# Three-layer graph recommender kernel in raw Bass: PSUM bank layout of the sparse and dense phases, and a compact DRAM copy of the node features for the gathers

A Trainium2 kernel in raw Bass, reviewed for correctness before it was run.

## The reference

~~~python
import numpy as np
import jax
import jax.numpy as jnp
def _softmax(x, axis=-1):
    return jax.nn.softmax(x, axis=axis)
def _gelu(x):
    return jax.nn.gelu(x, approximate=True)
def _silu(x):
    return jax.nn.silu(x)
def _sigmoid(x):
    return jax.nn.sigmoid(x)
def _layernorm(x, axis=-1, eps=1e-05):
    m = jnp.mean(x, axis=axis, keepdims=True)
    v = jnp.var(x, axis=axis, keepdims=True)
    return (x - m) / jnp.sqrt(v + eps)
def _scatter_add(tgt, idx, src, axis=0):
    return tgt.at[idx].add(src)
def _segment_sum(src, seg, n):
    return jax.ops.segment_sum(src, seg, n)
kernel_name = 'mk_rec_standalone_d1_rec_r8_666160'
def setup_inputs(seed: int=0):
    np.random.seed(seed)
    _w = jnp.asarray
    def _rec_inputs():
        import jax
        import jax.numpy as jnp
        _rk = jax.random.key(seed)
        r_x_ids = jax.random.randint(jax.random.fold_in(_rk, 1), (12500,), 0, 12500, jnp.int32)
        return r_x_ids
    r_x_ids = _rec_inputs()
    def _L0_rec_setup():
        import jax, jax.numpy as jnp
        import numpy as np
        N = 12500
        E = 400000
        D = 128
        NEG_SLOPE = 0.2
        def _spmm(row, col, vals, x):
            msg = vals[:, None] * x[col]
            return jax.ops.segment_sum(msg, row, num_segments=N)
        def _layer(x_prev, row, col, vals, W_a, b_a, W_b, b_b):
            h = _spmm(row, col, vals, x_prev)
            z = (h + x_prev) @ W_a.T + b_a + h * x_prev @ W_b.T + b_b
            return jnp.where(z >= 0, z, NEG_SLOPE * z)
        key = jax.random.key(seed)
        ks = jax.random.split(key, 16)
        x_ids = jnp.arange(N, dtype=jnp.int64) if jax.config.jax_enable_x64 else jnp.arange(N, dtype=jnp.int32)
        row = jax.random.randint(ks[0], (E,), 0, N)
        col = jax.random.randint(ks[1], (E,), 0, N)
        vals = jax.random.uniform(ks[2], (E,), dtype=jnp.float32)
        def xavier(k, shape):
            fan_in, fan_out = (shape[1], shape[0])
            limit = float(np.sqrt(6.0 / (fan_in + fan_out)))
            return jax.random.uniform(k, shape, jnp.float32, -limit, limit)
        emb = xavier(ks[3], (N, D))
        inp = {'x_ids': x_ids, 'row': row, 'col': col, 'vals': vals, 'emb': emb}
        names = ['W1_1', 'W1_2', 'W2_1', 'W2_2', 'W3_1', 'W3_2']
        for i, nm in enumerate(names):
            inp[nm] = xavier(ks[4 + i], (D, D))
            inp['b' + nm[1:]] = jnp.zeros((D,), jnp.float32)
        return inp
    _L0_rec_all = _L0_rec_setup()
    _L0_rec_in = {k: v for k, v in _L0_rec_all.items() if k in ('row', 'col', 'vals', 'emb', 'W1_1', 'b1_1', 'W1_2', 'b1_2', 'W2_1', 'b2_1', 'W2_2', 'b2_2', 'W3_1', 'b3_1', 'W3_2', 'b3_2')}
    del _L0_rec_all
    return {'r_x_ids': r_x_ids, 'L0_rec_row': _L0_rec_in['row'], 'L0_rec_col': _L0_rec_in['col'], 'L0_rec_vals': _L0_rec_in['vals'], 'L0_rec_emb': _L0_rec_in['emb'], 'L0_rec_W1_1': _L0_rec_in['W1_1'], 'L0_rec_b1_1': _L0_rec_in['b1_1'], 'L0_rec_W1_2': _L0_rec_in['W1_2'], 'L0_rec_b1_2': _L0_rec_in['b1_2'], 'L0_rec_W2_1': _L0_rec_in['W2_1'], 'L0_rec_b2_1': _L0_rec_in['b2_1'], 'L0_rec_W2_2': _L0_rec_in['W2_2'], 'L0_rec_b2_2': _L0_rec_in['b2_2'], 'L0_rec_W3_1': _L0_rec_in['W3_1'], 'L0_rec_b3_1': _L0_rec_in['b3_1'], 'L0_rec_W3_2': _L0_rec_in['W3_2'], 'L0_rec_b3_2': _L0_rec_in['b3_2']}
def reference(r_x_ids, L0_rec_row, L0_rec_col, L0_rec_vals, L0_rec_emb, L0_rec_W1_1, L0_rec_b1_1, L0_rec_W1_2, L0_rec_b1_2, L0_rec_W2_1, L0_rec_b2_1, L0_rec_W2_2, L0_rec_b2_2, L0_rec_W3_1, L0_rec_b3_1, L0_rec_W3_2, L0_rec_b3_2):
    import jax
    import jax.numpy as jnp
    def _L0_rec_ref(x_ids, row, col, vals, emb, W1_1, b1_1, W1_2, b1_2, W2_1, b2_1, W2_2, b2_2, W3_1, b3_1, W3_2, b3_2):
        import jax, jax.numpy as jnp
        import numpy as np
        N = 12500
        E = 400000
        D = 128
        NEG_SLOPE = 0.2
        def _spmm(row, col, vals, x):
            msg = vals[:, None] * x[col]
            return jax.ops.segment_sum(msg, row, num_segments=N)
        def _layer(x_prev, row, col, vals, W_a, b_a, W_b, b_b):
            h = _spmm(row, col, vals, x_prev)
            z = (h + x_prev) @ W_a.T + b_a + h * x_prev @ W_b.T + b_b
            return jnp.where(z >= 0, z, NEG_SLOPE * z)
        x = emb[x_ids]
        x1 = _layer(x, row, col, vals, W1_1, b1_1, W1_2, b1_2)
        x2 = _layer(x1, row, col, vals, W2_1, b2_1, W2_2, b2_2)
        x3 = _layer(x2, row, col, vals, W3_1, b3_1, W3_2, b3_2)
        return jnp.concatenate((x, x1, x2, x3), axis=1)
    y = _L0_rec_ref(r_x_ids, L0_rec_row, L0_rec_col, L0_rec_vals, L0_rec_emb, L0_rec_W1_1, L0_rec_b1_1, L0_rec_W1_2, L0_rec_b1_2, L0_rec_W2_1, L0_rec_b2_1, L0_rec_W2_2, L0_rec_b2_2, L0_rec_W3_1, L0_rec_b3_1, L0_rec_W3_2, L0_rec_b3_2)
    return y
_drawn_inputs = setup_inputs
def setup_inputs(seed=0):
    import zlib
    import numpy as np
    out = dict(_drawn_inputs(seed))
    spreads = {'L0_rec_b1_1': (0.0, 0.1),
     'L0_rec_b1_2': (0.0, 0.1),
     'L0_rec_b2_1': (0.0, 0.1),
     'L0_rec_b2_2': (0.0, 0.1),
     'L0_rec_b3_1': (0.0, 2.0),
     'L0_rec_b3_2': (0.0, 2.0)}
    factors = {'L0_rec_W1_2': 64.0}
    for name, (base, spread) in spreads.items():
        noise = np.random.default_rng([zlib.crc32(name.encode()), seed]).standard_normal(out[name].shape)
        drawn = base * np.exp(spread * noise) if base else spread * noise
        out[name] = jnp.asarray(drawn.astype(out[name].dtype))
    for name, factor in factors.items():
        out[name] = (out[name] * factor).astype(out[name].dtype)
    return out
~~~

## The kernel before

This version failed with a data race:

~~~text
PsumBankConflict: PSUM bank conflict (core 0): PE WRITE(ps) and the earlier Activation READ(ps) both use PSUM bank 7, partitions 0-31, and nothing orders them: the earlier instruction is Activation instruction #1066 and engine PE is only synchronized with Activation instructions through #1063. Two engines may not access one 2048-byte PSUM bank within the same 32-partition quadrant at the same time, reads included and whether or not their bytes overlap (here partitions 0-127 on Activation and 0-127 on PE): the bank is one single-ported RAM per partition and the hardware does not arbitrate. On trn2 the NEFF runs to completion and NRT reports TRAINIUM_NC_ERROR_TYPE_PSUM_COLLISION (NRT_EXEC_COMPLETED_WITH_ERR, code 1004), a colliding read can return corrupted data and a colliding Activation or DVE write is mostly dropped; measured for every pairing of a PE write, an Activation read or write and a DVE read or write in one block, clean across quadrants and across banks. Order the two with a semaphore wait, or put them on different banks. (neuron-cc's scheduler fences such pairs, in a pass concourse does not run; Tile serializes the accesses to each PSUM bank.)
Prior Instruction I-1215 : ACT Activation wait:S[new_turned]>=R[Activation_tmp_1201] out=[dt.float32@xT_set:[[12500, 128], [1, 250]]] in=[dt.float32@ps_set+3584:[[4096, 128], [1, 250]], 0, 1, 0] func=ActivationFunctionType.Copy  update:S[xT_ready]++1
[cut]
~~~

~~~python
from contextlib import ExitStack
import concourse.bass as bass
from concourse import mybir
F32 = mybir.dt.float32
BF16 = mybir.dt.bfloat16
I32 = mybir.dt.int32
ALU = mybir.AluOpType
ACT = mybir.ActivationFunctionType
AX = mybir.AxisListType
P = 128
N = 12500
E = 400000
D = 128
LAYERS = 3
SLOPE = 0.2
DMA = 16
BLK = 250
NB = N // BLK
HALF = BLK // 2
COLS = E // P
GRP = 5
RING = 4
STEP = GRP * RING
TILES = -(-(COLS + NB) // STEP) * STEP
STEPS = TILES // STEP
GROUPS = TILES // GRP
LANES = 25
RANKS = COLS // LANES
BANKL = 10
SR = 5
SOUT = RANKS // SR
OHW = LANES * NB
TAB = -(-TILES // P) * P
XG = 4
XGROUPS = N // (HALF * XG)
XR = RING * GRP // XG
XOUT = XGROUPS // XR
ROUND = 12582912.0
def graph_layers(nc, ids, row, col, vals, emb, weights, biases, out):
    ctx = ExitStack()
    with ctx:
        def sb(name, shape, dt=F32):
            return ctx.enter_context(nc.sbuf_tensor(name, shape, dt))
        def sem(name):
            return ctx.enter_context(nc.semaphore(name))
        sorted_edges = nc.dram_tensor("sorted_edges", [P * TILES, 3], F32, kind="Internal").ap()
        tile_offsets = nc.dram_tensor("tile_offsets", [P, TAB // P], I32, kind="Internal").ap()
        hT = sb("hT", [P, N])
        xT = sb("xT", [P, N])
        recs = sb("recs", [P, TILES, 3])
        xg = sb("xg", [P, RING * GRP, D])
        sel = sb("sel", [P, 2 * GRP, BLK])
        oh_tab = sb("oh_tab", [P, TAB])
        ranked = sb("ranked", [P, OHW])
        idx = sb("idx", [P, RING * GRP], I32)
        addr = sb("addr", [P, SR, LANES], I32)
        place = sb("place", [P, 4, LANES])
        stage = sb("stage", [P, SR, LANES, 3])
        w_sb = sb("w_sb", [P, LAYERS, 2, D])
        bias = sb("bias", [1, 3, LAYERS, D])
        iota_w = sb("iota_w", [P, BLK])
        iota_b = sb("iota_b", [P, NB])
        iota_t = sb("iota_t", [P, TAB // P])
        layer_no = sb("layer_no", [P, LAYERS])
        ident = sb("ident", [P, P])
        ones_f = sb("ones_f", [1, P])
        ones_b = sb("ones_b", [P, P], BF16)
        zero_b = sb("zero_b", [P, P], BF16)
        before = sb("before", [P, P], BF16)
        after = sb("after", [P, P], BF16)
        ids_c = sb("ids_c", [N // HALF, HALF], I32)
        ids_f = sb("ids_f", [N // HALF, HALF])
        ids_t = sb("ids_t", [HALF, N // HALF])
        tot_b = sb("tot_b", [P, NB])
        n_tiles = sb("n_tiles", [P, NB])
        end_tile = sb("end_tile", [P, NB])
        tab_f = sb("tab_f", [P, TAB // P])
        tab_i = sb("tab_i", [P, TAB // P], I32)
        ps = ctx.enter_context(nc.psum_tensor("ps", [P, 8, 512], F32))
        flat = recs[:, :, :].rearrange("p t c -> p (t c)")
        raw_row = flat[:, 0:COLS].bitcast(I32)
        raw_col = flat[:, COLS:2 * COLS].bitcast(I32)
        raw_val = flat[:, 2 * COLS:3 * COLS]
        rloc = flat[:, 0:COLS]
        block_of = hT[:, 0:COLS]
        w_raw = hT[:, 4000:4000 + 6 * D].rearrange("p (w d) -> p w d", d=D)
        tot = hT[:, 5000:5000 + OHW].rearrange("p (b l) -> p b l", l=LANES)
        scan_a = hT[:, 6500:6500 + OHW].rearrange("p (b l) -> p b l", l=LANES)
        scan_b = hT[:, 8000:8000 + OHW].rearrange("p (b l) -> p b l", l=LANES)
        base = hT[:, 9500:9500 + OHW].rearrange("p (b l) -> p b l", l=LANES)
        base_l = hT[0:1, 11000:11000 + OHW]
        zeros = sel[:, :, :].rearrange("p s w -> p (s w)")
        ZW = TILES * 3 // 4
        assert ZW <= 2 * GRP * BLK
        oh = oh_tab[:, :].bitcast(BF16)[:, 0:SR * OHW].rearrange("p (r l b) -> p r l b", r=SR, b=NB)
        table = oh_tab[0:1, :].bitcast(I32)
        sumT = [sel[:, 0, :], sel[:, 1, :]]
        prodT = [sel[:, 2, :], sel[:, 3, :]]
        zero_blk = sel[:, 4, :]
        low = [xg[0:HALF, 0:2, :], xg[0:HALF, 2:4, :]]
        x_new = [xg[0:HALF, 4:6, :], xg[0:HALF, 6:8, :]]
        acc = ps[:, 0:3, :]
        part = [ps[:, k % GRP, BLK * (k // GRP):BLK * (k // GRP + 1)] for k in range(2 * GRP)]
        zps = [ps[0:HALF, 5, 0:2 * D].rearrange("p (h d) -> p h d", h=2),
               ps[0:HALF, 6, 0:2 * D].rearrange("p (h d) -> p h d", h=2)]
        tps = [ps[:, 7, 0:BLK], ps[:, 7, 256:256 + BLK]]
        LANE_BANKS = [(0, BANKL), (1, BANKL), (2, LANES - 2 * BANKL)]
        x_rows = out.rearrange("n (l d) -> (n l) d", d=D)
        const_ready = sem("const_ready")
        edges_in = sem("edges_in")
        ids_in = sem("ids_in")
        w_in = sem("w_in")
        zero_filled = sem("zero_filled")
        zeros_ready = sem("zeros_ready")
        dve_link = sem("dve_link")
        rank_link = sem("rank_link")
        counted = sem("counted")
        ids_float = sem("ids_float")
        ids_turned = sem("ids_turned")
        ids_ready = sem("ids_ready")
        w_turned = sem("w_turned")
        w_ready = sem("w_ready")
        rloc_ready = sem("rloc_ready")
        onehot_ready = sem("onehot_ready")
        hist_done = sem("hist_done")
        base_ready = sem("base_ready")
        onehot2_ready = sem("onehot2_ready")
        rank_ready = sem("rank_ready")
        rank_read = sem("rank_read")
        addr_ready = sem("addr_ready")
        stage_ready = sem("stage_ready")
        scattered = [sem(f"scattered{r}") for r in range(SR)]
        tab_ready = sem("tab_ready")
        tab_stored = sem("tab_stored")
        tab_in = sem("tab_in")
        recs_in = sem("recs_in")
        x0_idx = sem("x0_idx")
        x0_got = [sem(f"x0_got{q}") for q in range(XR)]
        x0_turned = sem("x0_turned")
        x0_kept = sem("x0_kept")
        x0_stored = [sem(f"x0_stored{q}") for q in range(XR)]
        idx_ready = sem("idx_ready")
        pool_groups = sem("pool_groups")
        gathered = [sem(f"gathered{g}") for g in range(RING)]
        sel_ready = sem("sel_ready")
        part_ready = sem("part_ready")
        part_added = sem("part_added")
        sum_ready = sem("sum_ready")
        prod_ready = sem("prod_ready")
        blk_zeroed = sem("blk_zeroed")
        zconst_ready = sem("zconst_ready")
        z_ready = sem("z_ready")
        low_ready = sem("low_ready")
        new_ready = sem("new_ready")
        new_turned = sem("new_turned")
        xT_ready = sem("xT_ready")
        stored = [sem(f"stored{q}") for q in range(2)]
        CONSTS = 11
        HISTCREDIT = SR
        READYCREDIT = RING
        ADDCREDIT = 2 * GRP
        block = ctx.enter_context(nc.Block())
        @block.gpsimd
        def _(pool):
            g = nc.gpsimd
            g.memset(ident[:, :], 0.0).then_inc(const_ready, 1)
            g.memset(ones_f[:, :], 1.0).then_inc(const_ready, 1)
            g.memset(ones_b[:, :], 1.0).then_inc(const_ready, 1)
            g.memset(zero_b[:, :], 0.0).then_inc(const_ready, 1)
            pool.wait_ge(const_ready, 4)
            g.affine_select(out=ident[:, :], in_=ident[:, :], compare_op=ALU.not_equal, fill=1.0,
                            base=0, pattern=[[-1, P]], channel_multiplier=1).then_inc(const_ready, 1)
            g.affine_select(out=before[:, :], in_=ones_b[:, :], compare_op=ALU.is_gt, fill=0.0,
                            base=0, pattern=[[1, P]], channel_multiplier=-1).then_inc(const_ready, 1)
            g.affine_select(out=after[:, :], in_=ones_b[:, :], compare_op=ALU.is_ge, fill=0.0,
                            base=0, pattern=[[-1, P]], channel_multiplier=1).then_inc(const_ready, 1)
            g.iota(iota_b[:, :], pattern=[[1, NB]], base=0, channel_multiplier=0,
                   allow_small_or_imprecise_dtypes=True).then_inc(const_ready, 1)
            g.iota(iota_w[:, :], pattern=[[1, BLK]], base=0, channel_multiplier=0,
                   allow_small_or_imprecise_dtypes=True).then_inc(const_ready, 1)
            g.iota(iota_t[:, :], pattern=[[1, TAB // P]], base=0, channel_multiplier=TAB // P,
                   allow_small_or_imprecise_dtypes=True).then_inc(const_ready, 1)
            g.iota(layer_no[:, :], pattern=[[1, LAYERS]], base=0, channel_multiplier=0,
                   allow_small_or_imprecise_dtypes=True).then_inc(const_ready, 1)
            pool.sem_inc(hist_done, HISTCREDIT)
            pool.sem_inc(x0_kept, 1)
            pool.sem_inc(part_ready, READYCREDIT)
            pool.sem_inc(part_added, ADDCREDIT)
            def taken_up():
                pool.sem_inc(pool_groups, 1)
            with pool.Fori(0, XOUT) as j:
                for q in range(XR):
                    pool.wait_ge(x0_idx, j * XR + (q + 1))
                    taken_up()
                    for k in range(q * XG, q * XG + XG):
                        pool.indirect_dma_start(
                            out=xg[0:HALF, k, :], out_offset=None, in_=emb,
                            in_offset=bass.IndirectOffsetOnAxis(ap=idx[0:HALF, k:k + 1], axis=0),
                        ).then_inc(x0_got[q], DMA)
            pool.wait_ge(zero_filled, 4 * DMA)
            with pool.Fori(0, SOUT) as j:
                for r in range(SR):
                    pool.wait_ge(addr_ready, j * SR + (r + 1))
                    pool.wait_ge(stage_ready, j * SR + (r + 1))
                    taken_up()
                    for k in range(LANES):
                        pool.indirect_dma_start(
                            out=sorted_edges,
                            out_offset=bass.IndirectOffsetOnAxis(ap=addr[:, r, k:k + 1], axis=0),
                            in_=stage[:, r, k, :], in_offset=None,
                        ).then_inc(scattered[r], DMA)
            for q in range(XR):
                pool.wait_ge(x0_stored[q], XOUT * DMA)
            with pool.Fori(0, LAYERS) as la:
                with pool.Fori(0, STEPS) as i:
                    for gr in range(RING):
                        pool.wait_ge(idx_ready, la * GROUPS + i * RING + (gr + 1))
                        taken_up()
                        for k in range(gr * GRP, gr * GRP + GRP):
                            pool.indirect_dma_start(
                                out=xg[:, k, :], out_offset=None, in_=x_rows,
                                in_offset=bass.IndirectOffsetOnAxis(ap=idx[:, k:k + 1], axis=0),
                            ).then_inc(gathered[gr], DMA)
                pool.wait_ge(part_added, ADDCREDIT + la * TILES + TILES)
                pool.wait_ge(part_ready, READYCREDIT + la * GROUPS + GROUPS)
                def dense_pair(j, first):
                    for q in range(2):
                        if not first:
                            pool.wait_ge(z_ready, la * NB + j * 2 + (q - 1))
                        blk = bass.ds(j * (2 * BLK) + q * BLK, BLK)
                        g.tensor_tensor(prodT[q], hT[:, blk], xT[:, blk], ALU.mult).then_inc(prod_ready, 1)
                dense_pair(0, True)
                with pool.Fori(1, NB // 2) as j:
                    dense_pair(j, False)
                for q in range(2):
                    pool.wait_ge(stored[q], la * (NB // 2 * DMA) + NB // 2 * DMA)
        @block.sync
        def _(sp):
            for k, src in enumerate((row, col, vals)):
                dst = (raw_row, raw_col, raw_val)[k]
                sp.dma_start(dst, src.rearrange("(p c) -> p c", p=P)).then_inc(edges_in, DMA)
            sp.dma_start(ids_c[:, :], ids.rearrange("(c r) -> c r", r=HALF)).then_inc(ids_in, DMA)
            for k, w in enumerate(weights):
                sp.dma_start(w_raw[:, k, :], w).then_inc(w_in, DMA)
            for k, b in enumerate(biases):
                sp.dma_start(bias[0:1, 1 + k % 2, k // 2, :], b.rearrange("(a d) -> a d", a=1)).then_inc(w_in, DMA)
            sp.wait_ge(zeros_ready, 1)
            fill = sorted_edges.rearrange("(p t) c -> p (t c)", p=P)
            for k in range(4):
                sp.dma_start(fill[:, k * ZW:(k + 1) * ZW], zeros[:, 0:ZW]).then_inc(zero_filled, DMA)
            x0_out = out.rearrange("(n k r) f -> n r k f", k=XG, r=HALF)
            with sp.Fori(0, XOUT) as j:
                for q in range(XR):
                    sp.wait_ge(x0_got[q], j * (XG * DMA) + XG * DMA)
                    sp.dma_start(x0_out[bass.ds(j * XR + q, 1), :, :, 0:D].rearrange("a r k f -> (a r) k f"),
                                 xg[0:HALF, q * XG:q * XG + XG, :]).then_inc(x0_stored[q], DMA)
            sp.wait_ge(tab_ready, 1)
            sp.dma_start(tile_offsets, tab_i[:, :]).then_inc(tab_stored, DMA)
            sp.wait_ge(tab_stored, DMA)
            for r in range(SR):
                sp.wait_ge(scattered[r], SOUT * LANES * DMA)
            sp.dma_start(recs[:, :, :], sorted_edges.rearrange("(p t) c -> p t c", p=P)).then_inc(recs_in, DMA)
            sp.wait_ge(counted, RANKS)
            sp.dma_start(table, tile_offsets.rearrange("p t -> (p t)").rearrange("(a t) -> a t", a=1)).then_inc(tab_in, DMA)
            new_out = out.rearrange("(n h r) (l d) -> n l r h d", h=2, r=HALF, d=D)
            with sp.Fori(0, LAYERS) as la:
                with sp.Fori(0, NB // 2) as j:
                    for q in range(2):
                        sp.wait_ge(new_ready, la * NB + j * 2 + (q + 1))
                        sp.dma_start(
                            new_out[bass.ds(j * 2 + q, 1), bass.ds(la + 1, 1), :, :, :].rearrange("a b r h d -> (a b r) h d"),
                            x_new[q]).then_inc(stored[q], DMA)
            for q in range(2):
                sp.wait_ge(stored[q], LAYERS * (NB // 2) * DMA)
        @block.scalar
        def _(act):
            s = nc.scalar
            act.wait_ge(const_ready, CONSTS)
            act.wait_ge(ids_ready, 1)
            def x0_index(col0, q):
                s.activation(idx[0:HALF, q * XG:q * XG + XG], ids_t[:, col0], ACT.Copy).then_inc(x0_idx, 1)
            def x0_keep(n, count):
                act.wait_ge(x0_turned, count)
                s.activation(xT[:, bass.ds(n * (XG * HALF), XG * HALF)], ps[:, 3, 0:XG * HALF], ACT.Copy).then_inc(x0_kept, 1)
            for n in range(XR - 1):
                x0_index(slice(n * XG, n * XG + XG), n)
            x0_keep(0, 1)
            x0_index(slice((XR - 1) * XG, XR * XG), XR - 1)
            with act.Fori(0, XOUT - 1) as j:
                for q in range(XR):
                    x0_keep(j * XR + (q + 1), j * XR + (q + 2))
                    act.wait_ge(x0_stored[q], j * DMA + DMA)
                    x0_index(bass.ds(j * (XR * XG) + (XR + q) * XG, XG), q)
            for n in range(XGROUPS - XR + 1, XGROUPS):
                x0_keep(n, n + 1)
            act.wait_ge(edges_in, 3 * DMA)
            act.wait_ge(rloc_ready, 1)
            def stage_records(it, r):
                c = bass.ds(it * LANES, LANES)
                s.activation(stage[:, r, :, 0], raw_col[:, c], ACT.Copy)
                s.activation(stage[:, r, :, 1], rloc[:, c], ACT.Copy)
                s.activation(stage[:, r, :, 2], raw_val[:, c], ACT.Copy).then_inc(stage_ready, 1)
            for r in range(SR):
                stage_records(r, r)
            with act.Fori(1, SOUT) as j:
                for r in range(SR):
                    act.wait_ge(scattered[r], j * (LANES * DMA))
                    stage_records(j * SR + r, r)
            act.wait_ge(recs_in, DMA)
            with act.Fori(0, LAYERS) as la:
                with act.Fori(0, STEPS) as i:
                    for gr in range(RING):
                        act.wait_ge(part_ready, la * GROUPS + i * RING + (gr + 1))
                        s.activation(idx[:, gr * GRP:gr * GRP + GRP], recs[:, bass.ds(i * STEP + gr * GRP, GRP), 0],
                                     ACT.Identity, bias=layer_no[:, bass.ds(la, 1)],
                                     scale=float(LAYERS + 1)).then_inc(idx_ready, 1)
                def dense_pair(j, first):
                    n = la * NB + j * 2
                    for q in range(2):
                        act.wait_ge(z_ready, n + (q + 1))
                        if not first:
                            act.wait_ge(new_ready, n + (q - 1))
                        s.activation(low[q], zps[q], ACT.Copy, scale=SLOPE).then_inc(low_ready, 1)
                    if first:
                        act.wait_ge(zconst_ready, la + 1)
                    for q in range(2):
                        blk = bass.ds(j * (2 * BLK) + q * BLK, BLK)
                        s.activation(hT[:, blk], zero_blk, ACT.Copy).then_inc(blk_zeroed, 1)
                    for q in range(2):
                        blk = bass.ds(j * (2 * BLK) + q * BLK, BLK)
                        act.wait_ge(new_turned, n + (q + 1))
                        s.activation(xT[:, blk], tps[q], ACT.Copy).then_inc(xT_ready, 1)
                dense_pair(0, True)
                with act.Fori(1, NB // 2) as j:
                    dense_pair(j, False)
        @block.tensor
        def _(pe):
            t = nc.tensor
            pe.wait_ge(const_ready, CONSTS)
            pe.wait_ge(w_in, 4 * LAYERS * DMA)
            for k in range(2 * LAYERS):
                last = t.transpose(ps[:, 5 + k // 4, (k % 4) * D:(k % 4 + 1) * D], w_raw[:, k, :], ident[:, :])
            last.then_inc(w_turned, 1)
            pe.wait_ge(ids_float, 1)
            t.transpose(ps[0:HALF, 7, 0:N // HALF], ids_f[:, :], ident[0:N // HALF, 0:N // HALF]).then_inc(ids_turned, 1)
            pe.wait_ge(zeros_ready, 1)
            zb = zeros.bitcast(BF16)
            for a, lanes in LANE_BANKS:
                t.matmul(acc[:, a, 0:lanes * NB], zero_b[:, :], zb[:, 0:lanes * NB], start=True, stop=True)
            def hist(it, r):
                pe.wait_ge(onehot_ready, it + 1)
                for a, lanes in LANE_BANKS:
                    last = t.matmul(acc[:, a, 0:lanes * NB], ones_b[:, :],
                                    oh[:, r, a * BANKL:a * BANKL + lanes, :].rearrange("p l b -> p (l b)"),
                                    start=False, stop=True, skip_group_check=True)
                last.then_inc(hist_done, 1)
            with pe.Fori(0, XOUT) as j:
                for q in range(XR):
                    for r in range(SR):
                        hist(j * (XR * SR) + (q * SR + r), r)
                    pe.wait_ge(x0_got[q], j * (XG * DMA) + XG * DMA)
                    pe.wait_ge(x0_kept, j * XR + (q + 1))
                    for k in range(XG):
                        last = t.transpose(ps[:, 3, k * HALF:(k + 1) * HALF], xg[0:HALF, q * XG + k, :], ident[0:HALF, 0:HALF])
                    last.then_inc(x0_turned, 1)
            pe.wait_ge(base_ready, 1)
            for a, lanes in LANE_BANKS:
                t.matmul(acc[:, a, 0:lanes * NB], ones_f[0:1, :],
                         base_l[:, a * BANKL * NB:(a * BANKL + lanes) * NB], start=True, stop=True)
            with pe.Fori(0, SOUT) as j:
                for r in range(SR):
                    pe.wait_ge(onehot2_ready, j * SR + (r + 1))
                    for stage_, lhs in enumerate((before, after)):
                        if stage_:
                            pe.wait_ge(rank_read, j * SR + (r + 1))
                        for a, lanes in LANE_BANKS:
                            last = t.matmul(acc[:, a, 0:lanes * NB], lhs[:, :],
                                            oh[:, r, a * BANKL:a * BANKL + lanes, :].rearrange("p l b -> p (l b)"),
                                            start=False, stop=True, skip_group_check=True)
                        last.then_inc(counted if stage_ else rank_ready, 1)
            pe.wait_ge(w_ready, 1)
            with pe.Fori(0, LAYERS) as la:
                with pe.Fori(0, STEPS) as i:
                    for gr in range(RING):
                        n = la * GROUPS + i * RING
                        pe.wait_ge(gathered[gr], la * (STEPS * GRP * DMA) + i * (GRP * DMA) + GRP * DMA)
                        pe.wait_ge(sel_ready, n + (gr + 1))
                        pe.wait_ge(part_added, la * TILES + i * STEP + (gr + 1) * GRP)
                        for k in range(GRP):
                            last = t.matmul(part[(gr % 2) * GRP + k], xg[:, gr * GRP + k, :],
                                            sel[:, (gr % 2) * GRP + k, :], start=True, stop=True)
                        last.then_inc(part_ready, 1)
                def dense_pair(j, first):
                    n = la * NB + j * 2
                    for q in range(2):
                        pe.wait_ge(sum_ready, n + (q + 1))
                        pe.wait_ge(prod_ready, n + (q + 1))
                        if not first:
                            pe.wait_ge(new_ready, n + (q - 1))
                        for h in range(2):
                            rows = slice(h * HALF, (h + 1) * HALF)
                            t.matmul(zps[q][:, h, :], sumT[q][:, rows], w_sb[:, bass.ds(la, 1), 0, :].rearrange("p a d -> p (a d)"), start=True, stop=False)
                            t.matmul(zps[q][:, h, :], prodT[q][:, rows], w_sb[:, bass.ds(la, 1), 1, :].rearrange("p a d -> p (a d)"), start=False, stop=False)
                            last = t.matmul(zps[q][:, h, :], ones_f[0:1, 0:HALF], bias[0:1, 0, bass.ds(la, 1), :].rearrange("p a d -> p (a d)"),
                                            start=False, stop=True)
                        last.then_inc(z_ready, 1)
                    for q in range(2):
                        pe.wait_ge(new_ready, n + (q + 1))
                        if not first:
                            pe.wait_ge(xT_ready, n + (q - 1))
                        for h in range(2):
                            last = t.transpose(tps[q][:, h * HALF:(h + 1) * HALF], x_new[q][:, h, :], ident[0:HALF, 0:HALF])
                        last.then_inc(new_turned, 1)
                dense_pair(0, True)
                with pe.Fori(1, NB // 2) as j:
                    dense_pair(j, False)
        @block.vector
        def _(dve):
            v = nc.vector
            links = [0]
            def link(ins):
                links[0] += 1
                ins.then_inc(dve_link, 1)
                dve.wait_ge(dve_link, links[0])
            v.memset(zeros, 0.0).then_inc(zeros_ready, 1)
            dve.wait_ge(ids_in, DMA)
            v.tensor_copy(ids_f[:, :], ids_c[:, :]).then_inc(ids_float, 1)
            dve.wait_ge(ids_turned, 1)
            v.tensor_copy(ids_t[:, :], ps[0:HALF, 7, 0:N // HALF]).then_inc(ids_ready, 1)
            dve.wait_ge(edges_in, 3 * DMA)
            link(v.tensor_scalar(block_of, raw_row, -(BLK - 1) / 2, 1.0 / BLK, ALU.add, ALU.mult))
            link(v.tensor_scalar(block_of, block_of, ROUND, -ROUND, ALU.add, ALU.add))
            v.scalar_tensor_tensor(rloc, block_of, -float(BLK), raw_row, ALU.mult, ALU.add).then_inc(rloc_ready, 1)
            dve.wait_ge(const_ready, CONSTS)
            def one_hot(it, r):
                return v.tensor_tensor(oh[:, r, :, :],
                                       block_of[:, bass.ds(it * LANES, LANES)][:, :, None].to_broadcast([P, LANES, NB]),
                                       iota_b[:, None, :].to_broadcast([P, LANES, NB]), ALU.is_equal)
            with dve.Fori(0, SOUT) as j:
                for r in range(SR):
                    dve.wait_ge(hist_done, j * SR + (r + 1))
                    one_hot(j * SR + r, r).then_inc(onehot_ready, 1)
            dve.wait_ge(w_turned, 1)
            wf = w_sb[:, :, :, :].rearrange("p l k d -> p (l k d)")
            v.tensor_copy(wf[:, 0:4 * D], ps[:, 5, 0:4 * D])
            v.tensor_copy(wf[:, 4 * D:6 * D], ps[:, 6, 0:2 * D])
            v.tensor_tensor(bias[0:1, 0, :, :], bias[0:1, 1, :, :], bias[0:1, 2, :, :], ALU.add).then_inc(w_ready, 1)
            dve.wait_ge(hist_done, RANKS + SR)
            v.tensor_copy(tot[:, :, 0:2 * BANKL].rearrange("p b (a l) -> p a l b", a=2),
                          acc[:, 0:2, 0:BANKL * NB].rearrange("p a (l b) -> p a l b", b=NB))
            link(v.tensor_copy(tot[:, :, 2 * BANKL:LANES].rearrange("p b l -> p l b"),
                               acc[:, 2, 0:(LANES - 2 * BANKL) * NB].rearrange("p (l b) -> p l b", b=NB)))
            link(v.tensor_reduce(tot_b[:, :], tot, AX.X, ALU.add))
            link(v.tensor_scalar(n_tiles[:, :], tot_b[:, :], (P - 1) / 2, 1.0 / P, ALU.add, ALU.mult))
            link(v.tensor_scalar(n_tiles[:, :], n_tiles[:, :], ROUND, -ROUND, ALU.add, ALU.add))
            link(v.memset(tot_b[:, :], 1.0))
            link(v.tensor_tensor_scan(end_tile[:, :], tot_b[:, :], n_tiles[:, :], 0.0, ALU.mult, ALU.add))
            link(v.memset(scan_a, 1.0))
            v.memset(scan_a[:, :, 0:1], 0.0)
            v.tensor_copy(scan_b[:, :, 1:LANES], tot[:, :, 0:LANES - 1])
            link(v.tensor_tensor(tot_b[:, :], end_tile[:, :], n_tiles[:, :], ALU.subtract))
            link(v.tensor_scalar(scan_b[:, :, 0], tot_b[:, :], float(P), None, ALU.mult))
            link(v.tensor_tensor_scan(base.rearrange("p b l -> p (b l)"), scan_a.rearrange("p b l -> p (b l)"),
                                      scan_b.rearrange("p b l -> p (b l)"), 0.0, ALU.mult, ALU.add))
            v.tensor_copy(base_l.rearrange("p (l b) -> p b l", b=NB), base[0:1, :, :]).then_inc(base_ready, 1)
            big = ranked[:, :].rearrange("p (t b) -> p t b", b=NB)
            link(v.tensor_tensor(big, iota_t[:, :, None].to_broadcast([P, TAB // P, NB]),
                                 end_tile[:, None, :].to_broadcast([P, TAB // P, NB]), ALU.is_ge))
            link(v.tensor_reduce(tab_f[:, :], big, AX.X, ALU.add))
            v.tensor_scalar(tab_i[:, :], tab_f[:, :], float(NB - 1), float(BLK), ALU.min, ALU.mult).then_inc(tab_ready, 1)
            step_links = [0]
            def rank_step(it, r, j, first):
                def chain(ins):
                    step_links[0] += 1
                    ins.then_inc(rank_link, 1)
                    dve.wait_ge(rank_link, it * 4 + step_links[0])
                step_links[0] = 0
                dve.wait_ge(rank_ready, it + 1)
                v.tensor_tensor(ranked[:, 0:2 * BANKL * NB].rearrange("p (a x) -> p a x", a=2), acc[:, 0:2, 0:BANKL * NB],
                                oh[:, r, 0:2 * BANKL, :].rearrange("p (a l) b -> p a (l b)", a=2), ALU.mult)
                v.tensor_tensor(ranked[:, 2 * BANKL * NB:OHW], acc[:, 2, 0:(LANES - 2 * BANKL) * NB],
                                oh[:, r, 2 * BANKL:LANES, :].rearrange("p l b -> p (l b)"), ALU.mult).then_inc(rank_read, 1)
                dve.wait_ge(rank_read, it + 1)
                chain(v.tensor_reduce(place[:, 0, :], ranked[:, :].rearrange("p (l b) -> p l b", b=NB), AX.X, ALU.add))
                chain(v.tensor_scalar(place[:, 1, :], place[:, 0, :], -(P - 1) / 2, 1.0 / P, ALU.add, ALU.mult))
                chain(v.tensor_scalar(place[:, 2, :], place[:, 1, :], ROUND, -ROUND, ALU.add, ALU.add))
                chain(v.scalar_tensor_tensor(place[:, 3, :], place[:, 2, :], -float(P), place[:, 0, :], ALU.mult, ALU.add))
                if not first:
                    dve.wait_ge(scattered[r], j * (LANES * DMA))
                v.scalar_tensor_tensor(addr[:, r, :], place[:, 3, :], float(TILES), place[:, 2, :],
                                       ALU.mult, ALU.add).then_inc(addr_ready, 1)
            def rank_round(j, first):
                for r in range(SR):
                    one_hot(j * SR + r, r).then_inc(onehot2_ready, 1)
                    rank_step(j * SR + r, r, j, first)
            rank_round(0, True)
            with dve.Fori(1, SOUT) as j:
                rank_round(j, False)
            link(v.memset(hT[:, :], 0.0))
            dve.wait_ge(recs_in, DMA)
            dve.wait_ge(tab_in, DMA)
            with dve.Fori(0, LAYERS) as la:
                def select(t0, gr, k):
                    slot = (gr % 2) * GRP + k
                    at = bass.ds(t0 + (gr * GRP + k), 1)
                    return v.tensor_scalar(sel[:, slot, :], iota_w[:, :], recs[:, at, 1], recs[:, at, 2],
                                           ALU.is_equal, ALU.mult)
                def step(t0, i, last_step):
                    for gr in range(RING):
                        _, offs = nc.values_load_multi_w_load_instructions(
                            table[0:1, bass.ds(t0 + gr * GRP, GRP)], engines=[mybir.EngineType.DVE],
                            min_val=0, max_val=N - BLK, skip_runtime_bounds_check_because="the table holds offsets of blocks")
                        dve.wait_ge(part_ready, la * GROUPS + i * RING + (READYCREDIT + gr + 1))
                        for k in range(GRP):
                            dve.wait_ge(part_added, la * TILES + i * STEP + (ADDCREDIT + gr * GRP + k))
                            blk = hT[:, bass.ds(offs[k], BLK)]
                            v.tensor_tensor(blk, blk, part[(gr % 2) * GRP + k], ALU.add).then_inc(part_added, 1)
                            if not (last_step and gr == RING - 1):
                                built = select(t0, gr + 1, k)
                                if k == GRP - 1:
                                    built.then_inc(sel_ready, 1)
                for k in range(GRP):
                    built = select(0, 0, k)
                built.then_inc(sel_ready, 1)
                with dve.Fori(0, STEPS - 1) as i:
                    step(i * STEP, i, False)
                step((STEPS - 1) * STEP, STEPS - 1, True)
                dve.wait_ge(part_added, la * TILES + (ADDCREDIT + TILES))
                v.memset(zero_blk, 0.0).then_inc(zconst_ready, 1)
                def dense_pair(j, first):
                    n = la * NB + j * 2
                    for q in range(2):
                        blk = bass.ds(j * (2 * BLK) + q * BLK, BLK)
                        if not first:
                            dve.wait_ge(z_ready, n + (q - 1))
                        v.tensor_tensor(sumT[q], hT[:, blk], xT[:, blk], ALU.add).then_inc(sum_ready, 1)
                    for q in range(2):
                        dve.wait_ge(low_ready, n + (q + 1))
                        if not first:
                            dve.wait_ge(new_turned, n + (q - 1))
                            dve.wait_ge(stored[q], la * (NB // 2 * DMA) + j * DMA)
                        v.tensor_tensor(x_new[q], zps[q], low[q], ALU.max).then_inc(new_ready, 1)
                dense_pair(0, True)
                with dve.Fori(1, NB // 2) as j:
                    dense_pair(j, False)
                dve.wait_ge(blk_zeroed, la * NB + NB)
_INS = ["r_x_ids", "L0_rec_row", "L0_rec_col", "L0_rec_vals", "L0_rec_emb"]
_LAYERS = [("L0_rec_W%d_%d" % (la, k), "L0_rec_b%d_%d" % (la, k)) for la in (1, 2, 3) for k in (1, 2)]
def kernel(**inputs):
    import numpy as np
    import concourse.bacc as bacc
    from concourse.bass_utils import run_bass_kernel_spmd
    nc = bacc.Bacc("TRN2", target_bir_lowering=False, num_devices=1)
    arrays, aps = {}, {}
    for name in _INS + [n for pair in _LAYERS for n in pair]:
        a = np.ascontiguousarray(inputs[name])
        arrays["in_" + name] = a
        aps[name] = nc.dram_tensor("in_" + name, a.shape, mybir.dt.from_np(a.dtype), kind="ExternalInput").ap()
    out = nc.dram_tensor("out_x", (N, D * (LAYERS + 1)), F32, kind="ExternalOutput").ap()
    graph_layers(nc, *[aps[n] for n in _INS], [aps[w] for w, _ in _LAYERS], [aps[b] for _, b in _LAYERS], out)
    r = run_bass_kernel_spmd(nc, [arrays], core_ids=[0])
    return r.results[0]["out_x"]
~~~

## The change

The change gives each half of the sparse ping-pong its own three PSUM banks, and puts the dense outputs `zps` and the transpose outputs `tps` each in a bank of its own, so that no two engines meet in one bank. It also adds an internal DRAM tensor `x_now` that always holds the current layer's features as plain [N, D] rows. The gathers then use the edge's column id directly as row index, and the per-layer index arithmetic and its `layer_no` constant go away. Every feature store is issued twice, once to the output and once to `x_now`, and the completion waits are scaled to match.

~~~diff
--- before.py
+++ after.py
@@ -43,8 +43,9 @@
             return ctx.enter_context(nc.sbuf_tensor(name, shape, dt))
         def sem(name):
             return ctx.enter_context(nc.semaphore(name))
         sorted_edges = nc.dram_tensor("sorted_edges", [P * TILES, 3], F32, kind="Internal").ap()
+        x_now = nc.dram_tensor("x_now", [N, D], F32, kind="Internal").ap()
         tile_offsets = nc.dram_tensor("tile_offsets", [P, TAB // P], I32, kind="Internal").ap()
         hT = sb("hT", [P, N])
         xT = sb("xT", [P, N])
         recs = sb("recs", [P, TILES, 3])
@@ -60,9 +61,8 @@
         bias = sb("bias", [1, 3, LAYERS, D])
         iota_w = sb("iota_w", [P, BLK])
         iota_b = sb("iota_b", [P, NB])
         iota_t = sb("iota_t", [P, TAB // P])
-        layer_no = sb("layer_no", [P, LAYERS])
         ident = sb("ident", [P, P])
         ones_f = sb("ones_f", [1, P])
         ones_b = sb("ones_b", [P, P], BF16)
         zero_b = sb("zero_b", [P, P], BF16)
@@ -99,14 +99,12 @@
         zero_blk = sel[:, 4, :]
         low = [xg[0:HALF, 0:2, :], xg[0:HALF, 2:4, :]]
         x_new = [xg[0:HALF, 4:6, :], xg[0:HALF, 6:8, :]]
         acc = ps[:, 0:3, :]
-        part = [ps[:, k % GRP, BLK * (k // GRP):BLK * (k // GRP + 1)] for k in range(2 * GRP)]
-        zps = [ps[0:HALF, 5, 0:2 * D].rearrange("p (h d) -> p h d", h=2),
-               ps[0:HALF, 6, 0:2 * D].rearrange("p (h d) -> p h d", h=2)]
-        tps = [ps[:, 7, 0:BLK], ps[:, 7, 256:256 + BLK]]
+        part = [ps[:, 3 * g + k // 2, BLK * (k % 2):BLK * (k % 2 + 1)] for g in range(2) for k in range(GRP)]
+        zps = [ps[0:HALF, q, 0:2 * D].rearrange("p (h d) -> p h d", h=2) for q in range(2)]
+        tps = [ps[:, 2 + q, 0:BLK] for q in range(2)]
         LANE_BANKS = [(0, BANKL), (1, BANKL), (2, LANES - 2 * BANKL)]
-        x_rows = out.rearrange("n (l d) -> (n l) d", d=D)
         const_ready = sem("const_ready")
         edges_in = sem("edges_in")
         ids_in = sem("ids_in")
         w_in = sem("w_in")
@@ -154,9 +152,9 @@
         new_ready = sem("new_ready")
         new_turned = sem("new_turned")
         xT_ready = sem("xT_ready")
         stored = [sem(f"stored{q}") for q in range(2)]
-        CONSTS = 11
+        CONSTS = 10
         HISTCREDIT = SR
         READYCREDIT = RING
         ADDCREDIT = 2 * GRP
         block = ctx.enter_context(nc.Block())
@@ -178,10 +176,8 @@
                    allow_small_or_imprecise_dtypes=True).then_inc(const_ready, 1)
             g.iota(iota_w[:, :], pattern=[[1, BLK]], base=0, channel_multiplier=0,
                    allow_small_or_imprecise_dtypes=True).then_inc(const_ready, 1)
             g.iota(iota_t[:, :], pattern=[[1, TAB // P]], base=0, channel_multiplier=TAB // P,
-                   allow_small_or_imprecise_dtypes=True).then_inc(const_ready, 1)
-            g.iota(layer_no[:, :], pattern=[[1, LAYERS]], base=0, channel_multiplier=0,
                    allow_small_or_imprecise_dtypes=True).then_inc(const_ready, 1)
             pool.sem_inc(hist_done, HISTCREDIT)
             pool.sem_inc(x0_kept, 1)
             pool.sem_inc(part_ready, READYCREDIT)
@@ -209,17 +205,17 @@
                             out_offset=bass.IndirectOffsetOnAxis(ap=addr[:, r, k:k + 1], axis=0),
                             in_=stage[:, r, k, :], in_offset=None,
                         ).then_inc(scattered[r], DMA)
             for q in range(XR):
-                pool.wait_ge(x0_stored[q], XOUT * DMA)
+                pool.wait_ge(x0_stored[q], XOUT * 2 * DMA)
             with pool.Fori(0, LAYERS) as la:
                 with pool.Fori(0, STEPS) as i:
                     for gr in range(RING):
                         pool.wait_ge(idx_ready, la * GROUPS + i * RING + (gr + 1))
                         taken_up()
                         for k in range(gr * GRP, gr * GRP + GRP):
                             pool.indirect_dma_start(
-                                out=xg[:, k, :], out_offset=None, in_=x_rows,
+                                out=xg[:, k, :], out_offset=None, in_=x_now,
                                 in_offset=bass.IndirectOffsetOnAxis(ap=idx[:, k:k + 1], axis=0),
                             ).then_inc(gathered[gr], DMA)
                 pool.wait_ge(part_added, ADDCREDIT + la * TILES + TILES)
                 pool.wait_ge(part_ready, READYCREDIT + la * GROUPS + GROUPS)
@@ -232,9 +228,9 @@
                 dense_pair(0, True)
                 with pool.Fori(1, NB // 2) as j:
                     dense_pair(j, False)
                 for q in range(2):
-                    pool.wait_ge(stored[q], la * (NB // 2 * DMA) + NB // 2 * DMA)
+                    pool.wait_ge(stored[q], la * (NB * DMA) + NB * DMA)
         @block.sync
         def _(sp):
             for k, src in enumerate((row, col, vals)):
                 dst = (raw_row, raw_col, raw_val)[k]
@@ -248,12 +244,15 @@
             fill = sorted_edges.rearrange("(p t) c -> p (t c)", p=P)
             for k in range(4):
                 sp.dma_start(fill[:, k * ZW:(k + 1) * ZW], zeros[:, 0:ZW]).then_inc(zero_filled, DMA)
             x0_out = out.rearrange("(n k r) f -> n r k f", k=XG, r=HALF)
+            x0_now = x_now.rearrange("(n k r) f -> n r k f", k=XG, r=HALF)
             with sp.Fori(0, XOUT) as j:
                 for q in range(XR):
                     sp.wait_ge(x0_got[q], j * (XG * DMA) + XG * DMA)
                     sp.dma_start(x0_out[bass.ds(j * XR + q, 1), :, :, 0:D].rearrange("a r k f -> (a r) k f"),
+                                 xg[0:HALF, q * XG:q * XG + XG, :]).then_inc(x0_stored[q], DMA)
+                    sp.dma_start(x0_now[bass.ds(j * XR + q, 1), :, :, :].rearrange("a r k f -> (a r) k f"),
                                  xg[0:HALF, q * XG:q * XG + XG, :]).then_inc(x0_stored[q], DMA)
             sp.wait_ge(tab_ready, 1)
             sp.dma_start(tile_offsets, tab_i[:, :]).then_inc(tab_stored, DMA)
             sp.wait_ge(tab_stored, DMA)
@@ -262,17 +261,20 @@
             sp.dma_start(recs[:, :, :], sorted_edges.rearrange("(p t) c -> p t c", p=P)).then_inc(recs_in, DMA)
             sp.wait_ge(counted, RANKS)
             sp.dma_start(table, tile_offsets.rearrange("p t -> (p t)").rearrange("(a t) -> a t", a=1)).then_inc(tab_in, DMA)
             new_out = out.rearrange("(n h r) (l d) -> n l r h d", h=2, r=HALF, d=D)
+            new_now = x_now.rearrange("(n h r) d -> n r h d", h=2, r=HALF)
             with sp.Fori(0, LAYERS) as la:
                 with sp.Fori(0, NB // 2) as j:
                     for q in range(2):
                         sp.wait_ge(new_ready, la * NB + j * 2 + (q + 1))
                         sp.dma_start(
                             new_out[bass.ds(j * 2 + q, 1), bass.ds(la + 1, 1), :, :, :].rearrange("a b r h d -> (a b r) h d"),
                             x_new[q]).then_inc(stored[q], DMA)
+                        sp.dma_start(new_now[bass.ds(j * 2 + q, 1), :, :, :].rearrange("a r h d -> (a r) h d"),
+                                     x_new[q]).then_inc(stored[q], DMA)
             for q in range(2):
-                sp.wait_ge(stored[q], LAYERS * (NB // 2) * DMA)
+                sp.wait_ge(stored[q], LAYERS * (NB // 2) * 2 * DMA)
         @block.scalar
         def _(act):
             s = nc.scalar
             act.wait_ge(const_ready, CONSTS)
@@ -288,9 +290,9 @@
             x0_index(slice((XR - 1) * XG, XR * XG), XR - 1)
             with act.Fori(0, XOUT - 1) as j:
                 for q in range(XR):
                     x0_keep(j * XR + (q + 1), j * XR + (q + 2))
-                    act.wait_ge(x0_stored[q], j * DMA + DMA)
+                    act.wait_ge(x0_stored[q], j * (2 * DMA) + 2 * DMA)
                     x0_index(bass.ds(j * (XR * XG) + (XR + q) * XG, XG), q)
             for n in range(XGROUPS - XR + 1, XGROUPS):
                 x0_keep(n, n + 1)
             act.wait_ge(edges_in, 3 * DMA)
@@ -311,10 +313,9 @@
                 with act.Fori(0, STEPS) as i:
                     for gr in range(RING):
                         act.wait_ge(part_ready, la * GROUPS + i * RING + (gr + 1))
                         s.activation(idx[:, gr * GRP:gr * GRP + GRP], recs[:, bass.ds(i * STEP + gr * GRP, GRP), 0],
-                                     ACT.Identity, bias=layer_no[:, bass.ds(la, 1)],
-                                     scale=float(LAYERS + 1)).then_inc(idx_ready, 1)
+                                     ACT.Copy).then_inc(idx_ready, 1)
                 def dense_pair(j, first):
                     n = la * NB + j * 2
                     for q in range(2):
                         act.wait_ge(z_ready, n + (q + 1))
@@ -537,9 +538,9 @@
                     for q in range(2):
                         dve.wait_ge(low_ready, n + (q + 1))
                         if not first:
                             dve.wait_ge(new_turned, n + (q - 1))
-                            dve.wait_ge(stored[q], la * (NB // 2 * DMA) + j * DMA)
+                            dve.wait_ge(stored[q], la * (NB * DMA) + j * (2 * DMA))
                         v.tensor_tensor(x_new[q], zps[q], low[q], ALU.max).then_inc(new_ready, 1)
                 dense_pair(0, True)
                 with dve.Fori(1, NB // 2) as j:
                     dense_pair(j, False)
~~~

## The check

The check is the build for the chip, then a run in the instruction-level simulator with its race detector on. The run must end, and the outputs must be finite and agree with the reference within bounds. The ways it can end:

A. it passes
B. a data race: two accesses to the same memory (SBUF, PSUM or DRAM) that nothing orders, a PSUM bank conflict among them
C. a semaphore race: a wait that different increments can meet, or an increment or clear that is not ordered with a wait and can change what the wait sees
D. deadlock or hang: instructions wait on each other for ever, whether the build finds the cycle, the simulator stops, or the run times out
E. NaN or inf turns up in an output or on the way
F. wrong values: finite, but they differ from the reference by more than the check allows
G. a read of memory that was never written or still holds another tile's data, or an access out of bounds
H. the build refuses the kernel: no space, an operand or instruction that the hardware rules do not allow, or a check of the builder such as low-precision accumulation
I. the chip stops the program with an error

## The review, before the run

The earlier run failed on the first `tps[0]` read of layer 0. Everything up to there had therefore run under the race detector, while the later dense pairs and layers 1 and 2 had not. Those paths and the edited lines carry the risk.

**PSUM banks, dense phase.**
- `zps[q]` is bank q and `tps[q]` is bank 2+q.
- PE rewrites `zps[q]` after `new_ready >= n + (q-1)`, which is exactly item (j-1, q). DVE's read comes after ACT's through `low_ready`, so both readers are covered.
- PE rewrites `tps[q]` after `xT_ready >= n + (q-1)`, the same item.
- While ACT reads `tps[0]` in bank 2, PE writes `tps[1]` in bank 3. The old conflict is gone.

**PSUM banks, sparse phase.**
- `part` gives banks 0,0,1,1,2 and 3,3,4,4,5, with columns up to 500 of 512.
- Group n+1's `sel_ready` is raised by a select that follows all of group n's adds on DVE. DVE reads only after the group's last matmul raises `part_ready`.
- Each matmul has `start=True, stop=True`. A later start in the bank clears bits, not data, as the Trainium skill's PSUM page says, so the first half stays readable.

**Phase borders, where banks are now shared.**
- Sparse to dense: PE waits `sum_ready`, which DVE raises after all its `part` reads.
- Dense to the next layer is the place that deserves least trust. `blk_zeroed` is raised before ACT's last `tps` reads, so it does not cover them.
- The order comes from another chain. ACT's next `idx_ready` follows those reads in program order, Pool waits for it before gathering, and PE waits `gathered[gr]` before writing banks 0-5.
- The same kind of chain already ordered ACT's last bank 3 read in `x0_keep` before the layer 0 matmuls.
- Bank 5 first held weights; `pe.wait_ge(w_ready, 1)` covers DVE's copy.

**`x_now` in DRAM.**
- The x0 stores write 25 groups of 500 rows, so all 12500 rows are written.
- Pool waits `XOUT * 2 * DMA` = 160 per q: 5 trips, 2 DMAs, 16 each.
- Layer stores overwrite rows only after `new_ready`, which lies behind every `part_ready` and so behind every `gathered`. No gather of that layer is still reading.
- The next layer's gathers wait `la * (NB * DMA) + NB * DMA`; one layer adds 25·2·16 = 800 = `NB * DMA`.

**Counts.**
- DVE's reuse of `x_new[q]` waits `la*800 + j*32`. Only pairs below j have been issued by then, so the value is met only when both DMAs of every pair have landed.
- ACT's `j * (2 * DMA) + 2 * DMA` is exact too, because the next x0 gather depends on this wait.
- The final SP wait is 3·25·32 = 2400, correct.
- `const_ready` now gets 4 memsets, 3 selects and 3 iotas: 10 = `CONSTS`.
- Per layer, `sel_ready` gets 636 = `GROUPS` and `part_added` gets 3180 = `TILES`. Because 636 is divisible by 4, ring slots and parity line up across layers.

**SBUF reuse.**
- `low` and `x_new` lie in `xg` slots 0-7. The next gathers follow both `stored` waits and `idx_ready`, which sits after all `new_turned`.
- `hT` zeroing by ACT follows both `z_ready` waits, so the sum and product reads are finished. DVE waits `blk_zeroed` before the next adds.
- The dense waits form no cycle between engines.

**Values.**
- `ACT.Copy` to int32 of exact column ids is the pattern already used in `x0_index`. Padding records are zero and gather row 0 with weight 0.
- `new_now` rows are `n*250 + h*125 + r`, matching `zps[:, h, :]`.
- Tile count is at most 3174 of 3180. Ranks and addresses stay below 2^24, so fp32 holds them exactly. `max(z, 0.2z)` is the leaky form.
- No use of `layer_no` or `x_rows` remains. The new slices have the rank of their rearranges.

Chances: A 0.80, B 0.07, C 0.02, D 0.03, E 0.01, F 0.03, G 0.01, H 0.02, I 0.01.

Forecast: A

## The result

The version passed the check.

## Why

**What the earlier failure pins down.** The report names Activation instruction #1066, reading `ps_set+3584`, which is 7·512, so bank 7 from column 0: `tps[0]`.

Counting only activations gives 25 + 25 for x0, 125·3 = 375 for staging, and 636 index copies, 1061 in all. Two `low` copies make 1063, two `hT` copies 1065. So #1066 is the first `xT` copy of layer 0.

PE was known to follow ACT only through #1063, the second `low` copy. That matches PE's `pe.wait_ge(new_ready, n + (q + 1))` for q = 1, behind which DVE had waited for `low_ready`. PE was writing `tps[1]` while ACT read `tps[0]`, both in bank 7.

**The repair.** `tps = [ps[:, 2 + q, 0:BLK] for q in range(2)]` gives each q its own bank. Within one bank, `pe.wait_ge(xT_ready, n + (q - 1))` orders the rewrite after the item that used it a pair earlier.

Putting `tps[q]` in the spare columns of bank q, beside `zps[q]`, would have failed. The next `zps[q]` write waits for `new_ready`, not for ACT's read of `tps[q]` (not run).

**Banks now shared between phases.** `part` covers banks 0 to 5, so sparse and dense work meet in banks 0 to 3.
- Into the dense phase, `pe.wait_ge(sum_ready, n + (q + 1))` follows DVE's last add.
- Into the next layer, ACT's `tps` reads precede its next `idx_ready` in code order. Pool waits for that before gathering, and PE waits for `gathered[gr]` before its first matmul. `blk_zeroed` would not do, because it is raised before those reads.

**`x_now` is overwritten in place.** The old gathers read one column group of `out` while the stores wrote another. Now both use the same rows. The first hazard below is new; the second was there before, over `out`, and its wait had to be rescaled.
- Stores against this layer's gathers: `new_ready` lies behind every `part_ready`, hence behind every `gathered`.
- Next gathers against these stores: `pool.wait_ge(stored[q], la * (NB * DMA) + NB * DMA)`. A layer adds 25 pairs · 2 DMAs · 16 = 800 = `NB * DMA`.

**Scaled waits.** Every wait on the doubled stores moved.
- x0: 5 · 2 · 16 = 160, in `XOUT * 2 * DMA`.
- ACT's reuse of x0 slots: 32 per trip.
- DVE's reuse of `x_new`: `la * (NB * DMA) + j * (2 * DMA)`.
- SP's end: 3 · 25 · 32 = 2400.

Each value is the full total of the DMAs that can have been issued by then, so no partial mix of two DMAs can meet it. Leaving Pool's x0 wait at 80 would have made it no wait at all: Pool's last `x0_idx` already lies behind ACT's wait for 4 · 32 = 128. No wait on `x0_stored` would then have covered the last trip's rows in `x_now` (not run).

**Constants and values.** Dropping the `layer_no` iota leaves 4 + 3 + 3 = 10 increments, and `CONSTS = 10`. An 11 would have left ACT, PE and DVE waiting for ever (not run). `x_now` has one row per node, so the bare column id is the right index.

**Not settled.** No run leaves out a part of the change. Moving `tps` answers the reported conflict. The old `part` layout was already ordered by `sel_ready` on reading, so the evidence does not show that its new banks were needed, nor that `x_now` was. The speed effect is not shown.

## On a chip

The Trainium skill's page "PSUM — Partial Sum Buffer" says the chip neither stalls nor arbitrates when two engines meet in one bank and quadrant; the race detector found no such unordered pair in this run, and the waits quoted above order the borders between phases, but no chip run is shown. Real engine and DMA timing, and the time cost of storing every feature twice, stay open.

## The review in hindsight

The forecast was right. The step that decided it was the dense-to-sparse border, where the review refused the obvious candidate: "`blk_zeroed` is raised before ACT's last `tps` reads, so it does not cover them." It then found the real chain through `idx_ready`, the gather and `gathered[gr]`. The counts of 160, 800 and 2400 closed the doubled stores, and the overwriting of `x_now` was checked in both directions.

Two places were thinner. "The earlier run failed on the first `tps[0]` read of layer 0" names the right read (the fault was raised at PE's write against it), but it was stated without the count that shows it: 1061 activations, then two `low` and two `hT` copies, then #1066. The review leans on it to call everything earlier exercised. "The dense waits form no cycle between engines" was also given without a trace; here the finished run, not the review, shows it.

## What to carry to other kernels

When PSUM banks are reassigned to cure a conflict, list for every bank all its users in all phases, and find the wait for each border between phases; a semaphore raised before the last read in code order does not cover that read. When a buffer that was written to fresh space becomes one overwritten in place, check both directions: the new writes against the old readers, and the next readers against the new writes. When a second DMA is added on an existing semaphore, recount every wait on it and make each one the full total of what can have been issued by then.
